# A change to a kernel

A Trainium2 kernel in Tile. Each change is traced through the code before it is run; then its result is given, and at the end why.

## The inputs

The reference program's inputs, by name, type and shape:

~~~text
L0_attn_x: float32 [4, 512, 256]
L0_attn_W_K: float32 [16, 128, 256]
L0_attn_W_Q: float32 [16, 128, 256]
L0_attn_W_V: float32 [16, 128, 256]
L0_attn_W_O: float32 [256, 2048]
L0_ffn_down_w: float32 [256, 128]
L0_ffn_down_b: float32 [128]
L0_ffn_up_w: float32 [128, 256]
L0_ffn_up_b: float32 [256]
L0_ffn_router_w: float32 [256, 8]
L0_ffn_router_b: float32 [8]
L0_ffn_shared_w1: float32 [128, 128]
L0_ffn_shared_b1: float32 [128]
L0_ffn_shared_w2: float32 [128, 128]
L0_ffn_shared_b2: float32 [128]
L0_ffn_core_w: float32 [256, 256]
L0_ffn_core_b: float32 [256]
L0_ffn_e0_w1: float32 [128, 128]
L0_ffn_e0_b1: float32 [128]
L0_ffn_e0_w2: float32 [128, 128]
L0_ffn_e0_b2: float32 [128]
L0_ffn_e1_w1: float32 [128, 256]
L0_ffn_e1_b1: float32 [256]
L0_ffn_e1_w2: float32 [256, 128]
L0_ffn_e1_b2: float32 [128]
L0_ffn_e2_w1: float32 [128, 384]
L0_ffn_e2_b1: float32 [384]
L0_ffn_e2_w2: float32 [384, 128]
L0_ffn_e2_b2: float32 [128]
L0_ffn_e3_w1: float32 [128, 512]
L0_ffn_e3_b1: float32 [512]
L0_ffn_e3_w2: float32 [512, 128]
L0_ffn_e3_b2: float32 [128]
L0_ffn_e4_w1: float32 [128, 128]
L0_ffn_e4_b1: float32 [128]
L0_ffn_e4_w2: float32 [128, 128]
L0_ffn_e4_b2: float32 [128]
L0_ffn_e5_w1: float32 [128, 256]
L0_ffn_e5_b1: float32 [256]
L0_ffn_e5_w2: float32 [256, 128]
L0_ffn_e5_b2: float32 [128]
L0_ffn_e6_w1: float32 [128, 384]
L0_ffn_e6_b1: float32 [384]
L0_ffn_e6_w2: float32 [384, 128]
L0_ffn_e6_b2: float32 [128]
L0_ffn_e7_w1: float32 [128, 512]
L0_ffn_e7_b1: float32 [512]
L0_ffn_e7_w2: float32 [512, 128]
L0_ffn_e7_b2: float32 [128]
L0_c: float32 [4, 256]
L0_wmod: float32 [256, 1536]
~~~

## The kernel

This version passes the check below. Parts that the changes do not touch are left out, as marked.

~~~python
from contextlib import ExitStack
import numpy as np
import concourse.bass as bass
import concourse.tile as tile
from concourse import mybir
from concourse.bass import ts
from concourse.masks import make_causal_mask, make_identity
# ... lines 8 to 13 stand in the diff
PSUM = bass.MemoryType.PSUM
P = 128
B, S, D = 4, 512, 256
H, DH = 16, 128
NT = S // P
DC = D // P
HG = 4
NG = H // HG
L = 128
HID = (128, 256, 384, 512, 128, 256, 384, 512)
E = len(HID)
# ... lines 25 to 30 stand in the diff
U_W1, U_W2, U_LAST, U_CORE, U_DOWN = 0, 5, 10, 11, 12
UP_AT = 2 * P
C_B1, C_B2, C_DOWN = 0, NCH + 1, NCH + 1 + E + 1
C_END = C_DOWN + 1
R_UP, R_CORE, R_ROUTER, R_COST, R_DESC = 0, D, 2 * D, 2 * D + E, 2 * D + 2 * E
R_END = R_DESC + E
E_AT = (256, 0, 384, 768)
E_STEP = 384
E_END = 1280
R = 32
NB = P // R
PAIR_AT = (0, 4, 7, 9)
PAIRS = 10
# ... lines 44 to 49 stand in the diff
    tc: tile.TileContext,
    x: bass.AP,
    wqk: bass.AP,
    wv: bass.AP,
    wo: bass.AP,
    wf: bass.AP,
    router: bass.AP,
    cols: bass.AP,
    rows: bass.AP,
    c_t: bass.AP,
    wmod: bass.AP,
    out: bass.AP,
):
    nc = tc.nc
    const = ctx.enter_context(tc.tile_pool(name="const", bufs=1))
    work = ctx.enter_context(tc.tile_pool(name="work", bufs=2))
    small = ctx.enter_context(tc.tile_pool(name="small", bufs=2))
    psum = ctx.enter_context(tc.tile_pool(name="psum", bufs=2, space=PSUM))
    dram = ctx.enter_context(tc.tile_pool(name="dram", bufs=1, space=bass.MemoryType.DRAM))
    def mm3(o, w, m, start: bool, stop: bool):
        (wh, wl), (mh, ml) = w, m
        nc.tensor.matmul(o, lhsT=wl, rhs=mh, start=start, stop=False)
        nc.tensor.matmul(o, lhsT=wh, rhs=ml, start=False, stop=False)
        nc.tensor.matmul(o, lhsT=wh, rhs=mh, start=False, stop=stop)
    def f32(a: bass.AP) -> bass.AP:
# ... lines 75 to 88 stand in the diff
    def load_x(b: int):
# ... lines 90 to 96 stand in the diff
        nc.sync.dma_start(st, src)
        if tag == "wu":
            u = const.tile([P, 2, 512], F32R, tag=tag, name=nm, bufs=10)
        else:
            u = work.tile([P, 2, 512], F32R, tag=tag, name=nm)
# ... lines 102 to 135 stand in the diff
    nc.vector.memset(mask[:, : NT - 1, :], 0.0)
    make_causal_mask(nc, mask[:, NT - 1, :], mask_val=MASKED)
    maskf = mask.rearrange("p t k -> p (t k)")
    def spread(k: int, n: int) -> bass.AP:
        return ident[:n, k : k + 1].to_broadcast([n, P])
    sc_e = small.tile([P, DC, B], F32, tag="silu_e", name="sc_e")
    nc.scalar.activation(sc_e, cT, AF.Exp, scale=-1.0)
    sc_d = small.tile([P, DC, B], F32, tag="silu_d", name="sc_d")
    nc.vector.tensor_scalar(sc_d, sc_e, 1.0, None, ALU.add)
    sc_r = small.tile([P, DC, B], F32, tag="silu_r", name="sc_r")
# ... lines 146 to 187 stand in the diff
            pg, lhsT=spread(b, B), rhs=gates[:, which, :], start=True, stop=True
        )
        t = const.tile([P, D], F32, tag=f"gate{b}", name=f"gate_{b}_{which}")
        nc.scalar.copy(t, pg)
        return t
    def normed(b: int, which: int):
        st = small.tile([P, NT, 6], F32, tag="st", name=f"st_{b}_{which}")
        mv = small.tile([P, NT, 2], F32, tag="mv", name=f"mv_{b}_{which}")
        for t in range(NT):
            nc.vector.bn_stats(st[:, t, :], xs[b][:, t, :])
# ... lines 198 to 212 stand in the diff
                xn[:, :, t, :],
                xs[b][:, t, :].rearrange("p (c d) -> p c d", c=DC),
                mv[:, t, 0:1],
                rstd[:, t : t + 1],
                ALU.subtract,
                ALU.mult,
            )
        return xn
    def modulated(b: int, which: int, xn):
        hF = xn.rearrange("p c t d -> p c (t d)")
        hi = const.tile([P, DC, S], F32R, tag=f"hTh{b}", name=f"hTh_{b}_{which}")
        lo = const.tile([P, DC, S], F32R, tag=f"hTl{b}", name=f"hTl_{b}_{which}")
        for c in range(DC):
# ... lines 226 to 297 stand in the diff
        tot = small.tile([P, NT], F32, tag="tot", name=f"tot_{b}_{h}", bufs=4)
        inv = small.tile([P, NT], F32, tag="inv", name=f"inv_{b}_{h}", bufs=4)
        for t in range(NT):
            n = (t + 1) * P
            ps = psum.tile([P, S], F32, tag="sc", name=f"ps_{b}_{h}_{t}")
            if t == 0:
                nc.tensor.matmul(ps[:, :n], lhsT=q[0], rhs=k[0], start=True, stop=True)
            else:
                at = ts(t - 1, P)
                mm3(ps[:, :n], (q[1][:, at], q[2][:, at]), (k[1][:, :n], k[2][:, :n]), True, True)
            et = e[:, E_AT[t] : E_AT[t] + n]
            nc.vector.tensor_tensor_reduce(
                out=et,
                in0=ps[:, :n],
                in1=maskf[:, S - n :],
                scale=-SCALE,
                scalar=BIG,
                op0=ALU.add,
                op1=ALU.min,
                accum_out=nm[:, t : t + 1],
            )
# ... lines 319 to 329 stand in the diff
        to = tb.rearrange("p i (n r) -> p n i r", r=R)
        nc.vector.transpose(to[:, 0], blocks[:, E_AT[0] // P])
        for c in range(NT):
            t = max(c, 1)
            n = NT - t
            first = PAIR_AT[c] + t - c
            at, step = E_AT[t] // P + c, E_STEP // P
            nc.vector.transpose(
                to[:, first : first + n], blocks[:, at : at + (n - 1) * step + 1 : step]
            )
        moved = dram.tile([NB, R, NB, X], F32, tag="moved", name=f"moved_{b}_{h}")
# ... lines 341 to 344 left out
        aT = work.tile([P, NB, X], F32, tag="aT", name=f"aT_{b}_{h}", bufs=3)
        nc.sync.dma_start(aT, moved.rearrange("i s a x -> (i s) a x"))
        return aT
    def parted(b: int, h: int, aT):
        hi = work.tile([P, NB, X_LAST], F32R, tag="aTh", name=f"aTh_{b}_{h}")
        full = aT[:, :, :X_LAST]
        nc.scalar.copy(hi, full)
        lo = full.bitcast(F32R)
        rest(nc.gpsimd, lo, full, hi)
        return hi, lo, aT[:, :, X_LAST:]
    def mixed(b: int, h: int, aT):
        hi, lo, last = aT
        vh, vl, vf = vs[b, h // 2]
        d = ts(h % 2, DH)
        pz = psum.tile([P, NB, NT, R], F32, tag="av", name=f"pz_{b}_{h}", bufs=1)
        for c in range(NT - 1):
            s = slice(PAIR_AT[c] * R, PAIR_AT[c + 1] * R)
            mm3(pz[:, :, c:, :], (vh[:, c, d], vl[:, c, d]), (hi[:, :, s], lo[:, :, s]), c == 0, False)
        nc.tensor.matmul(pz[:, :, NT - 1, :], lhsT=vf[:, d], rhs=last, start=False, stop=True)
        zh = work.tile([P, S], F32R, tag="zh", name=f"zh_{b}_{h}", bufs=3)
        zl = work.tile([P, S], F32R, tag="zl", name=f"zl_{b}_{h}", bufs=3)
        by_block = "p (t a r) -> p a t r"
        nc.scalar.copy(zh.rearrange(by_block, a=NB, r=R), pz)
        rest(
            nc.vector,
            zl.rearrange(by_block, a=NB, r=R),
            pz,
            zh.rearrange(by_block, a=NB, r=R),
        )
        return zh, zl
    def pair(a: bass.AP) -> bass.AP:
        return a.unsqueeze(1).to_broadcast([P, 2, a.shape[-1]])
    outs: dict[tuple[int, int], list] = {}
    def project_out(b: int, h: int, z):
        g, j = h // HG, h % HG
        if j == 0:
            outs[b, g] = [
                psum.tile([P, 2, D], F32, tag=f"po{u}", name=f"po_{b}_{g}_{u}", bufs=1)
                for u in range(NT // 2)
            ]
        for u, po in enumerate(outs[b, g]):
            for t in range(2):
                tok = ts(2 * u + t, P)
                mm3(
                    po[:, t, :],
                    (z[0][:, tok], z[1][:, tok]),
                    part(wo_u[h // 2], (h % 2) * D, D),
                    j == 0 and t == 0,
                    j == HG - 1 and t == 1,
                )
            if j == HG - 1:
                tmp = work.tile([P, 2, D], F32, tag="tmp", name=f"tmp_{b}_{g}_{u}")
                nc.vector.tensor_tensor(tmp, po, pair(gate_a[b]), ALU.mult)
                xu = xs[b][:, 2 * u : 2 * u + 2, :]
                nc.gpsimd.tensor_tensor(xu, xu, tmp, ALU.add)
    def each(a: bass.AP) -> bass.AP:
# ... lines 401 to 423 stand in the diff
        nc.scalar.activation(lg, lg, AF.Exp)
        nc.vector.tensor_reduce(sm, lg, AX.X, ALU.add)
        nc.vector.reciprocal(sm, sm)
        nc.vector.tensor_tensor(lg, lg, each(sm), ALU.mult)
        def top(nm):
            m, s, first, hot = t2("m" + nm), t3("s" + nm), t2("f" + nm), t3("h" + nm)
            nc.vector.tensor_reduce(m, lg, AX.X, ALU.max)
            nc.vector.tensor_tensor(s, lg, each(m), ALU.is_equal)
            nc.vector.tensor_tensor(s, s, row(R_DESC), ALU.mult)
            nc.vector.tensor_reduce(first, s, AX.X, ALU.max)
            nc.vector.tensor_tensor(hot, s, each(first), ALU.is_equal)
# ... lines 435 to 440 left out
        nc.scalar.activation(g2, g2, AF.Exp)
        nc.vector.tensor_scalar(g1, g2, 1.0, None, ALU.add)
        nc.vector.reciprocal(g1, g1)
        nc.vector.tensor_mul(g2, g2, g1)
        nc.vector.tensor_tensor(hot1, hot1, each(g1), ALU.mult)
        nc.vector.tensor_tensor(hot2, hot2, each(g2), ALU.mult)
        nc.vector.tensor_tensor(hot1, hot1, hot2, ALU.add)
        gt = small.tile([P, NT, 2, E], F32, tag="r_gt", name=f"r_gt_{b}", bufs=B)
        hi = gt[:, :, 0, :].bitcast(F32R)
        nc.vector.tensor_copy(hi, hot1)
        rest(nc.vector, gt[:, :, 1, :], hot1, hi)
        return gt
# ... lines 453 to 462 stand in the diff
    ]
# ... lines 464 to 492 stand in the diff
            else:
                start_batch(b + 1)
        if b == 0 and h < HG:
            if h + 2 < HG:
                wqk_u[h + 2] = load_unit(wqk[h + 2], f"wqk{h + 2}")
            if h == 0:
# ... lines 499 to 506 stand in the diff
        waiting.append((b, h, turned(b, h, e)))
        if b == B - 1 and h + HG < H:
            wqk_u[h + HG] = load_unit(wqk[h + HG], f"wqk{h + HG}")
            if h % 2 == 0:
                wv_u[(h + HG) // 2] = load_unit(wv[(h + HG) // 2], f"wv{(h + HG) // 2}")
        if b == 0 and h >= HG and h % 2 == 0:
# ... lines 513 to 534 stand in the diff
        )
    def w2(i: int):
# ... lines 537 to 626 stand in the diff
                    rhs=gT,
                    start=True,
                    stop=True,
                )
                spreads[e] = work.tile([P, S], F32, tag="tmp", name=f"spread_{b}_{e}")
# ... lines 632 to 684 stand in the diff
    a = {k.removeprefix("L0_"): np.asarray(v) for k, v in inputs.items()}
    def chunked(w):
        return w.reshape(-1, P, w.shape[1]).transpose(1, 0, 2).reshape(P, -1)
    def heads(w):
        return w.reshape(H, DH, DC, P).transpose(0, 3, 2, 1)
    q, k, v = (heads(a[f"attn_W_{n}"]) for n in "QKV")
    firsts = [a[f"ffn_e{e}_w1"] for e in range(E)] + [a["ffn_shared_w1"]]
    seconds = [a[f"ffn_e{e}_w2"] for e in range(E)] + [a["ffn_shared_w2"]]
    b1s = [a[f"ffn_e{e}_b1"] for e in range(E)] + [a["ffn_shared_b1"]]
    b2s = [a[f"ffn_e{e}_b2"] for e in range(E)] + [a["ffn_shared_b2"]]
    w1 = np.concatenate(firsts, axis=1)
    w2 = np.concatenate([chunked(w) for w in seconds], axis=1)
# ... lines 697 to 734 left out
    arrays, args = {}, []
    for name, v in packed.items():
        v = np.ascontiguousarray(v)
        arrays[f"in_{name}"] = v
        args.append(
            nc.dram_tensor(
# ... lines 741 to 748 left out
~~~

## The check

Each version is built for the chip and then run in the instruction-level simulator with its race detector on. The run must end, and the outputs must be finite and agree with the reference within bounds. A version can fail by a data race, a semaphore race, a deadlock, NaN or inf, wrong values, a read of memory that it has not written, or a refusal by the build. The simulator fills memory that was never written with NaN and refuses most reads of bytes that still belong to an earlier tile. Tile gives a tile its slot at its first write; tiles of one tag take their slots in the order in which the code first writes them, while other ready work may be reordered; a deadlock over slots is found when the kernel is built. The race detector takes semaphore waits and drains, with what follows from them, as order. Queue order serves between TensorE's matmuls and transposes, except in the row-tile case below; on another engine it does not order a compute instruction's write after an earlier compute instruction's read, whatever the distance. It also counts as data races, when nothing orders them, two engines on one PSUM bank and 32-partition quadrant, reads included; two matmuls from different row tiles of one tiling mode into one bank and quadrant; and two Pool instructions in which different Q7 cores both read or both write the same 16 partitions, the cores being counted from each operand's start partition. A wait on an engine's compute instruction covers its earlier compute instructions. Most reads of SBUF or PSUM bytes last written under another tensor's name are refused, padding included.

## Change 1, to the kernel above

~~~diff
--- before.py
+++ after.py
@@ -8,6 +8,7 @@
 from concourse._compat import with_exitstack
 F32 = mybir.dt.float32
 F32R = mybir.dt.float32r
+I32 = mybir.dt.int32
 AF = mybir.ActivationFunctionType
 ALU = mybir.AluOpType
 AX = mybir.AxisListType
@@ -25,6 +26,7 @@
 NCH = sum(HID) // P
 COST_LAMBDA = 1e-07
 LN_EPS = 1e-05
+RSQRT_BITS = float(0x5F3759DF)
 SCALE = 1.0 / DH**0.5
 MASKED = -1e10
 BIG = 3e38
@@ -44,6 +46,14 @@
 X = PAIRS * R
 X_LAST = PAIR_AT[NT - 1] * R
 LAG = 3
+LATE_UNITS = (
+    (3, "wu", 0),
+    (U_CORE, "T", 2),
+    (8, "wu", 4),
+    (4, "wu", 4),
+    (9, "aTh", 5),
+    (U_LAST, "aTh", 6),
+)
 @with_exitstack
 def adaln_attention_moe_kernel(
     ctx: ExitStack,
@@ -75,14 +85,9 @@
         return a.bitcast(F32)
     def rest(eng, lo, full, hi):
         eng.tensor_tensor(lo, full, f32(hi), ALU.subtract)
+    ctx.enter_context(tc.manual_schedule(engines={mybir.EngineType.PE}))
     cT = const.tile([P, DC, B], F32, tag="cT", name="cT")
     nc.sync.dma_start(cT, c_t.rearrange("(c p) b -> p c b", p=P))
-    wm = {}
-    for n in range(3):
-        for c in range(DC):
-            tag = ("zh", "zl")[c]
-            wm[n, c] = work.tile([P, 512], F32, tag=tag, name=f"wmod_{n}_{c}", bufs=3)
-            nc.sync.dma_start(wm[n, c], wmod[ts(c, P), ts(n, 512)])
     xs = []
     for b in range(B):
         xs.append(const.tile([P, NT, D], F32, tag=f"x{b}", name=f"x{b}"))
@@ -90,7 +95,13 @@
         nc.sync.dma_start(
             xs[b], x[b * S : (b + 1) * S, :].rearrange("(t p) d -> p t d", p=P)
         )
-    def load_unit(src: bass.AP, nm: str, early: bool = False, tag: str = "wu"):
+    wm = {}
+    def load_wm(n: int):
+        for c in range(DC):
+            tag = ("zh", "zl")[c]
+            wm[n, c] = work.tile([P, 512], F32, tag=tag, name=f"wmod_{n}_{c}", bufs=3)
+            nc.sync.dma_start(wm[n, c], wmod[ts(c, P), ts(n, 512)])
+    def load_unit(src: bass.AP, nm: str, early: bool = False, tag: str = "wu", seen=None):
         st = work.tile([P, 512], F32, tag="stage", name=f"st_{nm}")
         n = src.shape[-1]
         st = st[:, :n]
@@ -102,34 +113,65 @@
         hi, lo = u[:, 0, :n], u[:, 1, :n]
         if early:
             nc.scalar.copy(hi, st)
-            rest(nc.vector, lo, st, hi)
         else:
             nc.gpsimd.tensor_scalar(hi, st, 1.0, 1.0, ALU.mult, ALU.mult)
-            rest(nc.gpsimd, lo, st, hi)
+        rest(nc.gpsimd, lo, st, hi)
+        if seen:
+            seen(st)
         return hi, lo
     def part(u, at: int, n: int):
         return u[0][:, at : at + n], u[1][:, at : at + n]
+    later: dict[int, list] = {}
     wqk_u: dict[int, tuple] = {}
     wv_u: dict[int, tuple] = {}
     wo_u: dict[int, tuple] = {}
     wf_u: dict[int, tuple] = {}
-    def load_wf(u: int, tag: str = "wu"):
+    gb1 = const.tile([P, NCH], F32, tag="gb1", name="gb1")
+    cpart = const.tile([P, NCH], F32, tag="cpart", name="cpart")
+    def constant_part(u: int, st: bass.AP):
+        i = (u - U_W2) * 4
+        pc = psum.tile([P, 4], F32, tag="pj", name=f"pc_{u}", bufs=3)
+        for k in range(4):
+            nc.tensor.matmul(
+                pc[:, k : k + 1],
+                lhsT=st[:, ts(k, P)],
+                rhs=gb1[:, i + k : i + k + 1],
+                start=True,
+                stop=True,
+            )
+        nc.vector.tensor_copy(cpart[:, i : i + 4], pc)
+    def load_wf(u: int, tag: str = "wu", at: int | None = None):
+        def constant(st):
+            if at is None:
+                constant_part(u, st)
+            else:
+                later.setdefault(at, []).append((constant_part, u, st))
         wf_u[u] = load_unit(
-            wf[:, u * 512 : min((u + 1) * 512, wf.shape[1])], f"wf{u}", tag=tag
+            wf[:, u * 512 : min((u + 1) * 512, wf.shape[1])],
+            f"wf{u}",
+            tag=tag,
+            seen=constant if U_W2 <= u < U_LAST else None,
         )
+    ct = const.tile([P, C_END], F32, tag="cols", name="cols")
+    nc.gpsimd.dma_start(ct, cols)
+    b1 = ct[:, C_B1:C_B2]
+    nc.scalar.activation(gb1, b1[:, :NCH], AF.Gelu)
     load_x(0)
+    load_wm(0)
     wv_u[0] = load_unit(wv[0], "wv0", True)
     wqk_u[0] = load_unit(wqk[0], "wqk0", True)
+    load_wm(1)
+    load_wm(2)
     wqk_u[1] = load_unit(wqk[1], "wqk1", True)
     for b in range(1, B):
         load_x(b)
-    ct = const.tile([P, C_END], F32, tag="cols", name="cols")
-    nc.gpsimd.dma_start(ct, cols)
     rt = const.tile([P, R_END], F32, tag="rows", name="rows")
     nc.gpsimd.dma_start(rt, rows.partition_broadcast(P))
     router_w = const.tile([P, DC, E], F32, tag="router", name="router")
     nc.gpsimd.dma_start(router_w, router.rearrange("p (c n) -> p c n", n=E))
-    b1 = ct[:, C_B1:C_B2]
+    rw = const.tile([P, DC, 2, E], F32R, tag="rw", name="rw")
+    nc.vector.tensor_copy(rw[:, :, 0, :], router_w)
+    rest(nc.vector, rw[:, :, 1, :], router_w, rw[:, :, 0, :])
     ident = const.tile([P, P], F32, tag="ident", name="ident")
     make_identity(nc, ident)
     mask = const.tile([P, NT, P], F32, tag="mask", name="mask")
@@ -146,42 +188,43 @@
     nc.vector.reciprocal(sc_r, sc_d)
     sc = small.tile([P, DC, B], F32, tag="silu", name="sc")
     nc.vector.tensor_mul(sc, cT, sc_r)
-    modr = []
-    for n in range(3):
-        pm = psum.tile([P, 512], F32, tag="pj", name=f"pm_{n}", bufs=3)
-        for c in range(DC):
-            nc.tensor.matmul(
-                pm[:B, :],
-                lhsT=sc[:, c, :],
-                rhs=wm[n, c],
-                start=(c == 0),
-                stop=(c == DC - 1),
-            )
-        modr.append(work.tile([B, 512], F32, tag="kl" if n else "kh", name=f"modr_{n}"))
-        nc.vector.tensor_copy(modr[n], pm[:B, :])
-    def mod_cols(f: int, n: int) -> bass.AP:
-        return modr[f // 512][:, f % 512 : f % 512 + n]
-    pt = psum.tile([P, 8, B], F32, tag="pj", name="pt_mod", bufs=3)
-    firsts = [0, P, D, D + P, 3 * D, 3 * D + P, 4 * D, 4 * D + P]
-    for i, f in enumerate(firsts):
-        nc.tensor.transpose(pt[:, i, :], mod_cols(f, P), ident[:B, :B])
+    def mod_w(c: int, f: int, n: int) -> bass.AP:
+        return wm[f // 512, c][:, f % 512 : f % 512 + n]
     modT = const.tile([P, 8, B], F32, tag="modT", name="modT")
-    for i in (0, 4):
-        nc.vector.tensor_copy(modT[:, i : i + 2, :], pt[:, i : i + 2, :])
-        nc.vector.tensor_scalar(
-            modT[:, i + 2 : i + 4, :], pt[:, i + 2 : i + 4, :], 1.0, None, ALU.add
-        )
+    def modulation(which: int):
+        pt = psum.tile([P, 4, B], F32, tag="pj", name=f"pt_mod_{which}", bufs=3)
+        for i in range(4):
+            for c in range(DC):
+                nc.tensor.matmul(
+                    pt[:, i, :],
+                    lhsT=mod_w(c, 3 * D * which + i * P, P),
+                    rhs=sc[:, c, :],
+                    start=(c == 0),
+                    stop=(c == DC - 1),
+                )
+        m = modT[:, 4 * which : 4 * which + 4, :]
+        nc.vector.tensor_copy(m[:, :2, :], pt[:, :2, :])
+        nc.vector.tensor_scalar(m[:, 2:, :], pt[:, 2:, :], 1.0, None, ALU.add)
     gates = const.tile([B, 2, D], F32, tag="gates", name="gates")
-    for i, f in enumerate((2 * D, 5 * D)):
-        g = mod_cols(f, D)
-        sgn = work.tile([B, D], F32, tag="tmp", name=f"g_sgn_{i}")
+    def make_gates():
+        pm = psum.tile([B, 2, D], F32, tag="pj", name="pm", bufs=3)
+        for i in range(2):
+            for c in range(DC):
+                nc.tensor.matmul(
+                    pm[:, i, :],
+                    lhsT=sc[:, c, :],
+                    rhs=mod_w(c, (3 * i + 2) * D, D),
+                    start=(c == 0),
+                    stop=(c == DC - 1),
+                )
+        g = work.tile([B, 2, D], F32, tag="kh", name="g_raw")
+        nc.scalar.copy(g, pm)
+        sgn = work.tile([B, 2, D], F32, tag="kl", name="g_sgn")
         nc.vector.tensor_scalar(sgn, g, 0.0, 2.0, ALU.is_ge, ALU.mult)
-        mag = work.tile([B, D], F32, tag="tmp", name=f"g_mag_{i}")
+        mag = work.tile([B, 2, D], F32, tag="tmp", name="g_mag")
         nc.vector.tensor_scalar(mag, g, -1.0, None, ALU.mult)
         nc.vector.scalar_tensor_tensor(mag, mag, 0.25, g, op0=ALU.max, op1=ALU.max)
-        nc.vector.scalar_tensor_tensor(
-            gates[:, i, :], sgn, 1.0, mag, op0=ALU.subtract, op1=ALU.mult
-        )
+        nc.vector.scalar_tensor_tensor(gates, sgn, 1.0, mag, op0=ALU.subtract, op1=ALU.mult)
     def gate_rows(b: int, which: int):
         pg = psum.tile([P, D], F32, tag="pj", name=f"pg_{b}_{which}", bufs=3)
         nc.tensor.matmul(
@@ -198,15 +241,18 @@
             nc.vector.bn_aggr(mv[:, t, :], st[:, t, :])
         ve = small.tile([P, NT], F32, tag="ve", name=f"ve_{b}_{which}")
         nc.vector.tensor_scalar(ve, mv[:, :, 1], LN_EPS, None, ALU.add)
-        r0 = small.tile([P, NT], F32, tag="r0", name=f"r0_{b}_{which}")
-        nc.scalar.activation(r0, ve, AF.Ln)
-        nc.scalar.activation(r0, r0, AF.Exp, scale=-0.5)
-        nt = small.tile([P, NT], F32, tag="nt", name=f"nt_{b}_{which}")
-        nc.vector.tensor_mul(nt, r0, r0)
-        nc.vector.tensor_mul(nt, nt, ve)
-        nc.vector.tensor_scalar(nt, nt, -0.5, 1.5, ALU.mult, ALU.add)
-        rstd = small.tile([P, NT], F32, tag="rstd", name=f"rstd_{b}_{which}")
-        nc.vector.tensor_mul(rstd, r0, nt)
+        half = small.tile([P, NT], I32, tag="half", name=f"half_{b}_{which}")
+        nc.vector.tensor_scalar(half, ve.bitcast(I32), 1, None, ALU.logical_shift_right)
+        bits = small.tile([P, NT], I32, tag="bits", name=f"bits_{b}_{which}")
+        nc.vector.tensor_scalar(bits, half, -1.0, RSQRT_BITS, ALU.mult, ALU.add)
+        rstd = bits.bitcast(F32)
+        for i in range(3):
+            nt = small.tile([P, NT], F32, tag="nt", name=f"nt_{b}_{which}_{i}")
+            nc.vector.tensor_mul(nt, rstd, rstd)
+            nc.vector.scalar_tensor_tensor(nt, nt, -0.5, ve, op0=ALU.mult, op1=ALU.mult)
+            to = small.tile([P, NT], F32, tag="rstd", name=f"rstd_{b}_{which}_{i}")
+            nc.vector.scalar_tensor_tensor(to, nt, 1.5, rstd, op0=ALU.add, op1=ALU.mult)
+            rstd = to
         xn = work.tile([P, DC, NT, P], F32, tag="xn", name=f"xn_{b}_{which}", bufs=1)
         for t in range(NT):
             nc.vector.tensor_scalar(
@@ -226,72 +272,71 @@
             ptr = psum.tile([P, S], F32, tag="pj", name=f"ptn_{b}_{which}_{c}", bufs=3)
             for t in range(NT):
                 nc.tensor.transpose(ptr[:, ts(t, P)], xn[:, c, t, :], ident)
-            nc.vector.tensor_scalar(
-                hF[:, c, :],
-                ptr,
-                modT[:, 4 * which + 2 + c, b : b + 1],
-                modT[:, 4 * which + c, b : b + 1],
-                ALU.mult,
-                ALU.add,
-            )
+            scale = modT[:, 4 * which + 2 + c, b : b + 1]
+            shift = modT[:, 4 * which + c, b : b + 1]
+            if c:
+                nc.scalar.activation(hF[:, c, :], ptr, AF.Identity, bias=shift, scale=scale)
+            else:
+                nc.vector.tensor_scalar(hF[:, c, :], ptr, scale, shift, ALU.mult, ALU.add)
             nc.scalar.copy(hi[:, c, :], hF[:, c, :])
             rest(nc.vector, lo[:, c, :], hF[:, c, :], hi[:, c, :])
-        return hF, hi, lo
+        return hi, lo
     hT: dict[int, tuple] = {}
     gate_a: dict[int, bass.AP] = {}
     vs: dict[tuple[int, int], tuple] = {}
     xns: dict[tuple[int, int], bass.AP] = {}
     def norm_batch(b: int, which: int):
         xns[b, which] = normed(b, which)
+    def gate_attention(b: int):
+        gate_a[b] = gate_rows(b, 0)
     def start_batch(b: int):
-        hT[b] = modulated(b, 0, xns[b, 0])[1:]
-        gate_a[b] = gate_rows(b, 0)
-    def values(b: int, pr: int):
+        hT[b] = modulated(b, 0, xns[b, 0])
+    def values(b: int, pr: int, u: int):
         hh, hl = hT[b]
-        vh = work.tile([P, NT - 1, 2 * DH], F32R, tag="vh", name=f"vh_{b}_{pr}", bufs=3)
-        vl = work.tile([P, NT - 1, 2 * DH], F32R, tag="vl", name=f"vl_{b}_{pr}", bufs=3)
-        vf = work.tile([P, 2 * DH], F32, tag="vf", name=f"vf_{b}_{pr}", bufs=3)
-        for u in range(NT // 2):
-            pv = psum.tile([P, 2, 2 * DH], F32, tag="pj", name=f"pv_{b}_{pr}_{u}", bufs=3)
-            for t in range(2):
-                tok = ts(2 * u + t, P)
-                for c in range(DC):
-                    mm3(
-                        pv[:, t, :],
-                        (hh[:, c, tok], hl[:, c, tok]),
-                        part(wv_u[pr], c * 2 * DH, 2 * DH),
-                        c == 0,
-                        c == DC - 1,
-                    )
-            n = 2 if u == 0 else 1
-            s = slice(2 * u, 2 * u + n)
-            nc.scalar.copy(vh[:, s, :], pv[:, :n, :])
-            rest(nc.vector, vl[:, s, :], pv[:, :n, :], vh[:, s, :])
-            if u:
-                nc.scalar.copy(vf, pv[:, 1, :])
-        vs[b, pr] = vh, vl, vf
-    def project(b: int, h: int):
-        hh, hl = hT[b]
-        got = []
-        for w, nm in enumerate("qk"):
-            pp = psum.tile([P, S], F32, tag="pj", name=f"p{nm}_{b}_{h}", bufs=3)
+        if u == 0:
+            vs[b, pr] = (
+                work.tile([P, NT - 1, 2 * DH], F32R, tag="vh", name=f"vh_{b}_{pr}", bufs=3),
+                work.tile([P, NT - 1, 2 * DH], F32R, tag="vl", name=f"vl_{b}_{pr}", bufs=3),
+                work.tile([P, 2 * DH], F32, tag="vf", name=f"vf_{b}_{pr}", bufs=3),
+            )
+        vh, vl, vf = vs[b, pr]
+        pv = psum.tile([P, 2, 2 * DH], F32, tag="pj", name=f"pv_{b}_{pr}_{u}", bufs=3)
+        for t in range(2):
+            tok = ts(2 * u + t, P)
             for c in range(DC):
                 mm3(
-                    pp,
-                    part(wqk_u[h], (DC * w + c) * DH, DH),
-                    (hh[:, c, :], hl[:, c, :]),
+                    pv[:, t, :],
+                    (hh[:, c, tok], hl[:, c, tok]),
+                    part(wv_u[pr], c * 2 * DH, 2 * DH),
                     c == 0,
                     c == DC - 1,
                 )
-            f = 0 if w else P
-            first = work.tile([P, P], F32, tag=f"{nm}f", name=f"{nm}f_{b}_{h}")
-            hi = work.tile([P, S - f], F32R, tag=f"{nm}h", name=f"{nm}h_{b}_{h}")
-            lo = work.tile([P, S - f], F32R, tag=f"{nm}l", name=f"{nm}l_{b}_{h}")
-            nc.scalar.copy(first, pp[:, :P])
-            nc.scalar.copy(hi, pp[:, f:])
-            rest(nc.vector, lo, pp[:, f:], hi)
-            got.append((first, hi, lo))
-        return got
+        n = 2 if u == 0 else 1
+        s = slice(2 * u, 2 * u + n)
+        nc.scalar.copy(vh[:, s, :], pv[:, :n, :])
+        rest(nc.vector, vl[:, s, :], pv[:, :n, :], vh[:, s, :])
+        if u:
+            nc.scalar.copy(vf, pv[:, 1, :])
+    def project(b: int, h: int, w: int):
+        hh, hl = hT[b]
+        nm = "qk"[w]
+        pp = psum.tile([P, S], F32, tag="pj", name=f"p{nm}_{b}_{h}", bufs=3)
+        for c in range(DC):
+            mm3(
+                pp,
+                part(wqk_u[h], (DC * w + c) * DH, DH),
+                (hh[:, c, :], hl[:, c, :]),
+                c == 0,
+                c == DC - 1,
+            )
+        f = 0 if w else P
+        first = work.tile([P, P], F32, tag=f"{nm}f", name=f"{nm}f_{b}_{h}")
+        hi = work.tile([P, S - f], F32R, tag=f"{nm}h", name=f"{nm}h_{b}_{h}")
+        lo = work.tile([P, S - f], F32R, tag=f"{nm}l", name=f"{nm}l_{b}_{h}")
+        nc.scalar.copy(first, pp[:, :P])
+        nc.scalar.copy(hi, pp[:, f:])
+        rest(nc.vector, lo, pp[:, f:], hi)
+        return first, hi, lo
     def weights(b: int, h: int, q, k):
         e = work.tile([P, E_END], F32, tag="e", name=f"e_{b}_{h}")
         nm = small.tile([P, NT], F32, tag="nmax", name=f"nmax_{b}_{h}", bufs=4)
@@ -319,11 +364,10 @@
             nc.scalar.activation(
                 et, et, AF.Exp, bias=nm[:, t : t + 1], scale=-1.0, accum_out=tot[:, t : t + 1]
             )
-        nc.vector.reciprocal(inv, tot)
-        for t in range(NT):
-            et = e[:, E_AT[t] : E_AT[t] + (t + 1) * P]
-            nc.gpsimd.tensor_scalar(et, et, inv[:, t : t + 1], 1.0, ALU.mult, ALU.mult)
-        return e
+            one = slice(t, t + 1)
+            nc.vector.reciprocal(inv[:, one], tot[:, one])
+            nc.gpsimd.tensor_scalar(et, et, inv[:, one], 1.0, ALU.mult, ALU.mult)
+            yield e
     def turned(b: int, h: int, e):
         tb = work.tile([P, NB, X], F32, tag="T", name=f"T_{b}_{h}")
         blocks = e.rearrange("p (n i s) -> p n i s", i=NB, s=R)
@@ -401,23 +445,25 @@
         return a.unsqueeze(2).to_broadcast([P, NT, E])
     def row(at: int) -> bass.AP:
         return rt[:, at : at + E].unsqueeze(1).to_broadcast([P, NT, E])
-    def route(b: int, hF):
+    def route(b: int, h):
         def t3(nm):
             return small.tile([P, NT, E], F32, tag=f"r_{nm}", name=f"r_{nm}_{b}", bufs=1)
         def t2(nm):
             return small.tile([P, NT], F32, tag=f"r_{nm}", name=f"r_{nm}_{b}", bufs=1)
-        pl = psum.tile([P, NT, E], F32, tag="pj", name=f"pl_{b}", bufs=3)
+        pl = psum.tile([P, NT, 2, E], F32, tag="pj", name=f"pl_{b}", bufs=3)
+        parts = [(c, a) for c in range(DC) for a in h]
         for t in range(NT):
-            for c in range(DC):
+            for i, (c, a) in enumerate(parts):
                 nc.tensor.matmul(
-                    pl[:, t, :],
-                    lhsT=hF[:, c, ts(t, P)],
-                    rhs=router_w[:, c, :],
-                    start=(c == 0),
-                    stop=(c == DC - 1),
+                    pl[:, t].rearrange("p k e -> p (k e)"),
+                    lhsT=a[:, c, ts(t, P)],
+                    rhs=rw[:, c].rearrange("p k e -> p (k e)"),
+                    start=(i == 0),
+                    stop=(i == len(parts) - 1),
                 )
         lg, mx, sm = t3("lg"), t2("mx"), t2("sm")
-        nc.vector.tensor_tensor(lg, pl, row(R_ROUTER), ALU.add)
+        nc.vector.tensor_reduce(lg, pl.rearrange("p t k e -> p t e k"), AX.X, ALU.add)
+        nc.vector.tensor_tensor(lg, lg, row(R_ROUTER), ALU.add)
         nc.vector.tensor_tensor(lg, lg, row(R_COST), ALU.subtract)
         nc.vector.tensor_reduce(mx, lg, AX.X, ALU.max)
         nc.vector.tensor_tensor(lg, lg, each(mx), ALU.subtract)
@@ -453,10 +499,11 @@
     h2T: dict[int, tuple] = {}
     routed: dict[int, bass.AP] = {}
     def before_ffn(b: int):
-        hF, hi, lo = modulated(b, 1, xns[b, 1])
-        h2T[b] = hi, lo
-        routed[b] = route(b, hF)
+        h2T[b] = modulated(b, 1, xns[b, 1])
+    def choose(b: int):
+        routed[b] = route(b, h2T[b])
     norm_batch(0, 0)
+    modulation(0)
     start_batch(0)
     order = [
         (b, h) for g in range(NG) for b in range(B) for h in range(g * HG, (g + 1) * HG)
@@ -464,29 +511,27 @@
     N = len(order)
     waiting = []
     done = []
-    def project_next(n: int):
-        b, h = order[n]
-        if h % 2 == 0:
-            values(b, h // 2)
-        return project(b, h)
-    later: dict[int, list] = {}
     def finish(n: int, b: int, h: int, z):
         project_out(b, h, z)
         if h == H - 1:
             later.setdefault(n + 1, []).append((norm_batch, b, 1))
-            later.setdefault(n + 2, []).append((before_ffn, b))
+            later.setdefault(n + 3, []).append((before_ffn, b))
+            later.setdefault(n + 4, []).append((choose, b))
     def part_one(k: int):
         b, h, aT = waiting[k]
         waiting[k] = b, h, parted(b, h, aT)
-    qk = project_next(0)
+    b, h = order[0]
+    values(b, h // 2, 0)
+    q, k = project(b, h, 0), project(b, h, 1)
+    later[1] = [(make_gates,)]
+    for b in range(B):
+        later[2 + b] = [(gate_attention, b)]
+    later[2 + B] = [(modulation, 1)]
     for n, (b, h) in enumerate(order):
-        e = weights(b, h, *qk)
-        for f, *args in later.pop(n, ()):
-            f(*args)
-        if len(waiting) > 1:
-            part_one(-2)
-        if done:
-            finish(n, *done.pop())
+        scores = weights(b, h, q, k)
+        nb, nh = order[n + 1] if n + 1 < N else (None, None)
+        next(scores)
+        next(scores)
         if n < B * HG and n % HG < 2 and b + 1 < B:
             if n % HG == 0:
                 norm_batch(b + 1, 0)
@@ -499,8 +544,22 @@
                 wv_u[1] = load_unit(wv[1], "wv1")
             if h in (1, 2):
                 wo_u[h - 1] = load_unit(wo[h - 1], f"wo{h - 1}")
-        if n + 1 < N:
-            qk = project_next(n + 1)
+        if nb is not None:
+            q = project(nb, nh, 0)
+        next(scores)
+        if nb is not None:
+            k = project(nb, nh, 1)
+        e = next(scores)
+        for f, *args in later.pop(n, ()):
+            f(*args)
+        if len(waiting) > 1:
+            part_one(-2)
+        if h % 2 == 0:
+            values(b, h // 2, 1)
+        elif nb is not None:
+            values(nb, nh // 2, 0)
+        if done:
+            finish(n, *done.pop())
         if len(waiting) == LAG:
             db, dh, aT = waiting.pop(0)
             done.append((db, dh, mixed(db, dh, aT)))
@@ -513,22 +572,8 @@
             u = h // 2
             wo_u[u] = load_unit(wo[u], f"wo{u}")
         if b == B - 1 and h + HG >= H:
-            for u in ((U_DOWN, 0), (5,), (1, 6), (2,))[h + HG - H]:
-                load_wf(u)
-    for k in range(-2, 0):
-        part_one(k)
-    for n, w in enumerate(waiting, N):
-        for f, *args in later.pop(n, ()):
-            f(*args)
-        finish(n, *done.pop())
-        done.append((*w[:2], mixed(*w)))
-    n = N + len(waiting)
-    finish(n, *done.pop())
-    for k in sorted(later):
-        for f, *args in later[k]:
-            f(*args)
-    for u, tag in ((7, "wu"), (3, "wu"), (8, "wu"), (4, "wu"), (9, "e"), (U_LAST, "e"), (U_CORE, "T")):
-        load_wf(u, tag)
+            for u in ((U_DOWN, 0), (1, 5), (6,), (2, 7))[h + HG - H]:
+                load_wf(u, at=n + 1)
     def w1(i: int):
         return part(wf_u[U_W1 + i // 4], (i % 4) * P, P) if i < NCH else part(
             wf_u[U_LAST], 0, P
@@ -537,90 +582,134 @@
         return part(wf_u[U_W2 + i // 4], (i % 4) * P, P) if i < NCH else part(
             wf_u[U_LAST], P, P
         )
-    gb1 = const.tile([P, NCH], F32, tag="gb1", name="gb1")
-    nc.scalar.activation(gb1, b1[:, :NCH], AF.Gelu)
-    gb1s = const.tile([P, NCH, 2], F32R, tag="gb1s", name="gb1s")
-    nc.vector.tensor_copy(gb1s[:, :, 0], gb1)
-    rest(nc.vector, gb1s[:, :, 1], gb1, gb1s[:, :, 0])
     chunks = [(e, c) for e, n in enumerate(HID) for c in range(n // P)]
-    pc = psum.tile([P, E, 2], F32, tag="pj", name="pc", bufs=3)
-    for i, (e, c) in enumerate(chunks):
-        for k, w in enumerate(w2(i)):
-            nc.tensor.matmul(
-                pc[:, e, :],
-                lhsT=w,
-                rhs=gb1s[:, i, :],
-                start=(c == 0 and k == 0),
-                stop=(c == HID[e] // P - 1 and k == 1),
-            )
     cexp = const.tile([P, E], F32, tag="cexp", name="cexp")
-    nc.vector.tensor_reduce(cexp, pc, AX.X, ALU.add)
-    csum = small.tile([P, 2], F32, tag="csum", name="csum")
-    nc.vector.tensor_reduce(csum[:, 0:1], cexp, AX.X, ALU.add)
-    nc.vector.tensor_reduce(csum[:, 1:2], ct[:, C_B2 : C_B2 + E], AX.X, ALU.add)
     cvec = const.tile([P, 1], F32, tag="cvec", name="cvec")
-    nc.vector.tensor_tensor(cvec, csum[:, 0:1], csum[:, 1:2], ALU.add)
-    nc.vector.scalar_tensor_tensor(
-        cvec, ct[:, C_B2 + E : C_B2 + E + 1], 0.1, cvec, op0=ALU.mult, op1=ALU.add
-    )
+    def constant_of(e: int):
+        i = chunks.index((e, 0))
+        nc.vector.tensor_reduce(
+            cexp[:, e : e + 1], cpart[:, i : i + HID[e] // P], AX.X, ALU.add
+        )
+    def constant_of_all():
+        csum = small.tile([P, 2], F32, tag="csum", name="csum", bufs=1)
+        nc.vector.tensor_reduce(csum[:, 0:1], cexp, AX.X, ALU.add)
+        nc.vector.tensor_reduce(csum[:, 1:2], ct[:, C_B2 : C_B2 + E], AX.X, ALU.add)
+        nc.vector.tensor_tensor(cvec, csum[:, 0:1], csum[:, 1:2], ALU.add)
+        nc.vector.scalar_tensor_tensor(
+            cvec, ct[:, C_B2 + E : C_B2 + E + 1], 0.1, cvec, op0=ALU.mult, op1=ALU.add
+        )
     both = const.tile([2 * E, E], F32R, tag="both", name="both")
     nc.vector.tensor_tensor(both, ident[: 2 * E, :E], ident[: 2 * E, E : 2 * E], ALU.add)
     obias = rt[:, R_UP:R_CORE]
     nc.vector.tensor_tensor(obias, rt[:, R_UP:R_CORE], rt[:, R_CORE:R_ROUTER], ALU.add)
-    def ffn(b: int):
+    def before_chunks(b: int):
         hh, hl = h2T[b]
         pd = psum.tile([P, S], F32, tag="pj", name=f"pd_{b}", bufs=3)
         for c in range(DC):
             mm3(pd, part(wf_u[U_DOWN], c * L, L), (hh[:, c, :], hl[:, c, :]), c == 0, c == DC - 1)
-        gf = work.tile([P, S], F32, tag="stage", name=f"gf_{b}")
+        gf = work.tile([P, S], F32, tag="e", name=f"gf_{b}")
         nc.scalar.activation(gf, pd, AF.Gelu, bias=ct[:, C_DOWN : C_DOWN + 1])
         ghh = work.tile([P, S], F32R, tag="vh", name=f"ghh_{b}", bufs=3)
         ghl = work.tile([P, S], F32R, tag="vl", name=f"ghl_{b}", bufs=3)
         nc.vector.tensor_copy(ghh, gf)
         rest(nc.vector, ghl, gf, ghh)
-        hF = work.tile([P, DC, S], F32, tag="T", name=f"h2F_{b}")
-        gxh = work.tile([P, DC, S], F32R, tag="aTh", name=f"gxh_{b}")
-        gxl = work.tile([P, DC, S], F32R, tag="aT", name=f"gxl_{b}", bufs=3)
-        for c in range(DC):
-            nc.gpsimd.tensor_tensor(hF[:, c, :], f32(hh[:, c, :]), f32(hl[:, c, :]), ALU.add)
-            nc.scalar.activation(hF[:, c, :], hF[:, c, :], AF.Gelu)
-            nc.gpsimd.tensor_scalar(gxh[:, c, :], hF[:, c, :], 1.0, 1.0, ALU.mult, ALU.mult)
-            rest(nc.gpsimd, gxl[:, c, :], hF[:, c, :], gxh[:, c, :])
         pgt = psum.tile([2 * E, NT, P], F32, tag="pj", name=f"pgt_{b}", bufs=3)
         for t in range(NT):
             nc.tensor.transpose(
                 pgt[:, t, :], routed[b][:, t].rearrange("p k e -> p (k e)"), ident
             )
-        gT = work.tile([2 * E, S], F32R, tag="kh", name=f"gT_{b}")
+        gT = work.tile([2 * E, S], F32R, tag="stage", name=f"gT_{b}")
         nc.vector.tensor_copy(gT, pgt.rearrange("e t p -> e (t p)"))
+        return ghh, ghl, gT
+    prepared: dict[int, tuple] = {}
+    def ffn(b: int):
+        hh, hl = h2T[b]
+        if b == 0:
+            prepared[b] = before_chunks(b)
+        ghh, ghl, gT = prepared[b]
         oacc = work.tile([P, S], F32, tag="kh", name=f"oacc_{b}")
         waiting = []
         accs = {}
+        spreads = {}
+        shared = (NCH, E, 0, 1)
+        order = [(i, e, c, HID[e] // P) for i, (e, c) in enumerate(chunks)]
+        order = [shared, *order] if b else [*order, shared]
+        last = order[-1][1]
+        mixed_out = []
         def second(i, e, c, n, act):
             if c == 0:
-                accs[e] = psum.tile([P, S], F32, tag=f"po{e % 2}", name=f"acc_{b}_{e}", bufs=1)
-            mm3(accs[e], w2(i), act, c == 0, c == n - 1)
+                accs[e] = psum.tile(
+                    [P, S],
+                    F32,
+                    tag=f"po{e % 2}" if b else "pj",
+                    name=f"acc_{b}_{e}",
+                    bufs=1 if b else 3,
+                )
+            acc = accs[e]
+            mm3(acc, w2(i), act, c == 0, c == n - 1)
             if c < n - 1:
                 return
+            if b == 0 and e < E:
+                constant_of(e)
+            if e == last:
+                oF = work.tile([P, S], F32, tag="kl", name=f"oF_{b}")
+                oh = work.tile([P, S], F32R, tag="kh", name=f"oh_{b}")
+                ol = work.tile([P, S], F32R, tag="kl", name=f"ol_{b}")
+                mixed_out.extend((oh, ol))
+                pieces = 2 if b == B - 1 else 1
+                for k in range(pieces):
+                    s = slice(k * S // pieces, (k + 1) * S // pieces)
+                    if e == E:
+                        nc.vector.scalar_tensor_tensor(
+                            oF[:, s], acc[:, s], 0.1, oacc[:, s], op0=ALU.mult, op1=ALU.add
+                        )
+                    else:
+                        nc.vector.scalar_tensor_tensor(
+                            oF[:, s],
+                            acc[:, s],
+                            cexp[:, e : e + 1],
+                            spreads[e][:, s],
+                            op0=ALU.subtract,
+                            op1=ALU.mult,
+                        )
+                        nc.vector.tensor_tensor(oF[:, s], oF[:, s], oacc[:, s], ALU.add)
+                    nc.vector.tensor_copy(oh[:, s], oF[:, s])
+                    rest(nc.vector, ol[:, s], oF[:, s], oh[:, s])
+                return
             if e == E:
-                nc.vector.scalar_tensor_tensor(
-                    oacc, accs[e], 0.1, oacc, op0=ALU.mult, op1=ALU.add
-                )
+                nc.vector.tensor_scalar(oacc, acc, 0.1, cvec, ALU.mult, ALU.add)
                 return
             to = oacc
-            if e:
+            if e or b:
                 to = work.tile([P, S], F32, tag="kl", name=f"part_{b}_{e}")
             nc.vector.scalar_tensor_tensor(
-                to, accs[e], cexp[:, e : e + 1], spreads[e], op0=ALU.subtract, op1=ALU.mult
-            )
-            if e:
+                to, acc, cexp[:, e : e + 1], spreads[e], op0=ALU.subtract, op1=ALU.mult
+            )
+            if e or b:
                 nc.gpsimd.tensor_tensor(oacc, oacc, to, ALU.add)
-        spreads = {}
-        for i in range(NCH + 1):
-            e, c = chunks[i] if i < NCH else (E, 0)
-            n = HID[e] // P if i < NCH else 1
+            if b == 0 and e == E - 1:
+                constant_of_all()
+                nc.gpsimd.tensor_scalar(oacc, oacc, cvec, 1.0, ALU.add, ALU.mult)
+        gxh = work.tile([P, DC, S], F32R, tag="aT", name=f"gxh_{b}", bufs=3)
+        gxl = work.tile([P, DC, S], F32R, tag="aT", name=f"gxl_{b}", bufs=3)
+        def rest_of_inputs():
+            hF = work.tile([P, DC, S], F32, tag="T", name=f"h2F_{b}")
+            for c in range(DC):
+                nc.gpsimd.tensor_tensor(hF[:, c, :], f32(hh[:, c, :]), f32(hl[:, c, :]), ALU.add)
+                nc.scalar.activation(hF[:, c, :], hF[:, c, :], AF.Gelu)
+                nc.gpsimd.tensor_scalar(gxh[:, c, :], hF[:, c, :], 1.0, 1.0, ALU.mult, ALU.mult)
+                rest(nc.gpsimd, gxl[:, c, :], hF[:, c, :], gxh[:, c, :])
+        def gate_outputs():
+            gate_b = gate_rows(b, 1)
+            gbias = work.tile([P, D], F32, tag="vf", name=f"gbias_{b}", bufs=3)
+            nc.gpsimd.tensor_tensor(gbias, obias, gate_b, ALU.mult)
+            for u in range(NT // 2):
+                xu = xs[b][:, 2 * u : 2 * u + 2, :]
+                nc.gpsimd.tensor_tensor(xu, xu, pair(gbias), ALU.add)
+            return gate_b
+        for k, (i, e, c, n) in enumerate(order):
             if e < E and c == 0:
-                psp = psum.tile([P, S], F32, tag="av", name=f"psp_{b}_{e}", bufs=1)
+                psp = psum.tile([P, S], F32, tag="pj", name=f"psp_{b}_{e}", bufs=3)
                 nc.tensor.matmul(
                     psp,
                     lhsT=both[:, e : e + 1].to_broadcast([2 * E, P]),
@@ -632,53 +721,97 @@
                 nc.scalar.copy(spreads[e], psp)
             ph = psum.tile([P, S], F32, tag="sc", name=f"ph_{b}_{i}")
             mm3(ph, w1(i), (ghh, ghl), True, True)
-            if len(waiting) == 2:
-                second(*waiting.pop(0))
-            hid = work.tile([P, S], F32, tag="stage", name=f"hid_{b}_{i}")
+            hid = work.tile(
+                [P, S], F32, tag="xn" if b and k % 3 == 2 else "e", name=f"hid_{b}_{i}",
+                bufs=1 if b and k % 3 == 2 else 2,
+            )
             nc.scalar.activation(hid, ph, AF.Gelu, bias=b1[:, i : i + 1])
-            ah = work.tile([P, S], F32R, tag="zh", name=f"ah_{b}_{i}", bufs=3)
-            al = work.tile([P, S], F32R, tag="zl", name=f"al_{b}_{i}", bufs=3)
+            at = "v" if k % 4 == 3 else "z"
+            ah = work.tile([P, S], F32R, tag=f"{at}h", name=f"ah_{b}_{i}", bufs=3)
+            al = work.tile([P, S], F32R, tag=f"{at}l", name=f"al_{b}_{i}", bufs=3)
             nc.vector.tensor_copy(ah, hid)
             rest(nc.vector, al, hid, ah)
+            if len(waiting) == 3:
+                second(*waiting.pop(0))
             waiting.append((i, e, c, n, (ah, al)))
-        for w in waiting:
-            second(*w)
-        oF = work.tile([P, S], F32, tag="kl", name=f"oF_{b}")
-        nc.scalar.activation(oF, oacc, AF.Identity, bias=cvec)
-        oh = work.tile([P, S], F32R, tag="zh", name=f"oh_{b}", bufs=3)
-        ol = work.tile([P, S], F32R, tag="zl", name=f"ol_{b}", bufs=3)
-        nc.vector.tensor_copy(oh, oF)
-        rest(nc.vector, ol, oF, oh)
-        gate_b = gate_rows(b, 1)
+            if k == 8:
+                rest_of_inputs()
+            if k == 14:
+                gate_b = gate_outputs()
+            if k == 16 and b + 1 < B:
+                prepared[b + 1] = before_chunks(b + 1)
+            yield
+        second(*waiting.pop(0))
+        pys = []
         for u in range(NT // 2):
-            py = psum.tile([P, 2, D], F32, tag="pj", name=f"py_{b}_{u}", bufs=3)
+            pys.append(psum.tile([P, 2, D], F32, tag="pj", name=f"py_{b}_{u}", bufs=3))
             for t in range(2):
                 tok = ts(2 * u + t, P)
                 for c in range(DC):
                     mm3(
-                        py[:, t, :],
+                        pys[u][:, t, :],
                         (gxh[:, c, tok], gxl[:, c, tok]),
                         part(wf_u[U_CORE], c * D, D),
-                        c == 0,
+                        c == 0 and t == 0,
                         False,
                     )
+            second(*waiting.pop(0))
+        yield
+        oh, ol = mixed_out
+        for u, py in enumerate(pys):
+            y = work.tile([P, 2, D], F32, tag="tmp", name=f"y_{b}_{u}")
+            xu = xs[b][:, 2 * u : 2 * u + 2, :]
+            r0 = b * S + 2 * u * P
+            for t in range(2):
+                tok = ts(2 * u + t, P)
                 mm3(
-                    py[:, t, :],
-                    (oh[:, tok], ol[:, tok]),
-                    part(wf_u[U_LAST], UP_AT, D),
-                    False,
-                    True,
+                    py[:, t, :], (oh[:, tok], ol[:, tok]), part(wf_u[U_LAST], UP_AT, D), False, t == 1
                 )
-            y = work.tile([P, 2, D], F32, tag="tmp", name=f"y_{b}_{u}")
-            nc.vector.tensor_tensor(y, py, pair(obias), ALU.add)
-            nc.vector.tensor_tensor(y, y, pair(gate_b), ALU.mult)
-            nc.gpsimd.tensor_tensor(y, y, xs[b][:, 2 * u : 2 * u + 2, :], ALU.add)
-            r0 = b * S + 2 * u * P
-            nc.sync.dma_start(
-                out[r0 : r0 + 2 * P, :].rearrange("(t p) d -> p t d", p=P), y
-            )
-    for b in range(B):
-        ffn(b)
+            if b < B - 1:
+                nc.vector.tensor_tensor(y, py, pair(gate_b), ALU.mult)
+                nc.gpsimd.tensor_tensor(y, y, xu, ALU.add)
+                nc.sync.dma_start(
+                    out[r0 : r0 + 2 * P, :].rearrange("(t p) d -> p t d", p=P), y
+                )
+            else:
+                for t in range(2):
+                    nc.vector.tensor_tensor(y[:, t, :], py[:, t, :], gate_b, ALU.mult)
+                    nc.vector.tensor_tensor(y[:, t, :], y[:, t, :], xu[:, t, :], ALU.add)
+                    nc.sync.dma_start(out[r0 + t * P : r0 + (t + 1) * P, :], y[:, t, :])
+        yield
+    def all_ffn():
+        before = None
+        for b in range(B):
+            f = ffn(b)
+            for i in range(NCH + 2):
+                next(f)
+                yield
+                if i == 3 and before:
+                    next(before)
+                    yield
+            before = f
+        next(before)
+        yield
+    part_one(-2)
+    steps = all_ffn()
+    n = N
+    going = True
+    while going:
+        for f, *args in later.pop(n, ()):
+            f(*args)
+        if done:
+            finish(n, *done.pop())
+        if waiting:
+            db, dh, aT = waiting.pop(0)
+            done.append((db, dh, mixed(db, dh, aT)))
+        if n == N:
+            part_one(-1)
+        for u, tag, at in LATE_UNITS:
+            if at == n - N:
+                load_wf(u, tag, n + 1)
+        for _ in range(2 if n - N <= LAG else 3):
+            going = next(steps, True) is None
+        n += 1
 def kernel(**inputs):
     import concourse.bacc as _bacc
     from concourse.bass_utils import run_bass_kernel_spmd as _run
~~~

### Trace

**Step 1. Inventory.**
- Constants: `I32`, `RSQRT_BITS` and `LATE_UNITS`.
- `manual_schedule` keeps TensorE in code order.
- `wm` loads move into `load_wm`, tags zh/zl. `load_unit` gains `seen`. Its early `rest` moves to gpsimd.
- `constant_part` fills `cpart` through a pj bank. `gb1`, `ct` and `rw` move or appear.
- `modulation(1)`, `make_gates` and `gate_attention` are deferred, using pj, kh, kl and tmp.
- rstd now comes from integer bits and three Newton rounds.
- `values` and `project` are split. `weights` becomes a generator.
- `route` uses the F32R parts, with `pl` as [P,4,2,8].
- The tail becomes a `while` that interleaves `finish`, late loads and `ffn` steps. `ffn` retags hid, ah, gT, gx, acc, psp and the outputs.

**Step 2. wm and the zh slots.** `modulation(0)` reads columns 0..511, so `wm[0,*]`. `make_gates` (n=1) reads 512..767 and 1280..1535. `modulation(1)` reads 768..1279 and stands in `later[6]`. So two of three zh slots stay busy until n=6, while `mixed` starts at n=3. Does TensorE lock up? At n=3 zh_0_0 takes the slot of `wm[0,0]`. At n=4 `finish` precedes `mixed`, so zh_0_0 is read and freed before zh_0_1 is needed; n=5 is alike. Slots come from a free pool, so one circulating slot suffices.

**Step 3. Gates and modulation.** `pm` is [4,2,256] fp32 = 2048 B, one bank. Its two groups run one after the other, so the second `start` clears bits only and the first sum's data stay. `pt` is the same. `g_raw` needs a kh slot at n=1: kh_0_2 is written, and kh_0_1 frees after the fourth `next(scores)`, which precedes `make_gates`. `gate_a[0]` is made at n=2, first needed at the `finish` of head 3, n=7. `modT`'s upper half is made at n=6, needed at n=58.

**Step 4. rstd.** The shift works on raw bits, and -1·half + magic is fp32 arithmetic. The Trainium skill (VectorE scalar operands page) says integers are exact only below 2^24, so the guess is rounded by tens of units. Each round gives r·(1.5 − 0.5·v·r²): `nt·-0.5·ve`, then `(nt+1.5)·rstd`. Three rounds from about 3% error reach fp32 level. The tag `rstd` alternates two slots, and each round reads only the one before it.

**Step 5. Heads.** n=0: scores t0,t1, q of head 1, t2, k of head 1, t3, then `values(0,0,1)`. `vs[0,0]` is complete before `mixed` at n=3. For pair p, vh is first written at 2p−1 and last read at 2p+4. Pair p+3 begins at 2p+5, so three slots hold. `part_one(-2)` at n=3 prepares head 1, while head 0 was prepared at n=2. At n=63 it prepares 61. Before the while it is 62, and at n=64 after the pop it is 63. `mixed` 61, 62, 63 run at n=64, 65, 66, each prepared.

**Step 6. Router.** `rw` [P,2,2,8] gives 16 moving columns. Four matmuls (two chunks by hi and lo) accumulate per t. The reduction over k adds both router parts, completing the product. Each t closes its group before the next start.

**Step 7. Weight units.** By n=63 the wu tag holds 12,0,1,5,6,2,7 plus wo6 and wo7, nine. Unit 3 at n=64 is the tenth. Units 8 and 4 at n=68 need wo6/wo7, the latter last read by `finish(63)` at n=67. Core takes T at n=66; 9 and 10 take aTh at n=69 and 70, after `mixed(63)` at n=66. Steps: k=0,1 at n=64, 2,3 at 65, up to 7 at 67; then 8–10, 11–13, 14–16, 17–19. Unit 3 is first used at k=12 (n=69), 4 at k=16 (n=70), 8 by second(12) at k=15, 9 by second(16) at k=19, 10 at k=20. All are loaded earlier.

**Step 8. Stage slots.** `gT_0` holds one of two from n=64. st_wf8 then holds the other until `constant_part(8)` at n=69, so st_wf4 waits. Does TensorE need unit 4 before that? Only at k=16, n=70, so no cycle. st_wf9 is released at n=70, then st_wf10. `gT_1` at k=16 follows psp_0_7, the last read of `gT_0`. `cpart` columns: unit 5 at n=62, 6 at 63, 7 at 64, 8 at 69, 9 at 70; `constant_of(6)` needs unit 8 at second(15), k=18. Written first.

**Step 9. ah/al and hid slots.** At k four ah are live, k−3..k, and one has k%4==3, leaving three in zh. During n=65, zh62, ah0 and ah1 fill it; ah2 waits for second(0) at k=3, which needs only ah0. At k=4, ah4 waits for ah1, read by second(1) in the same trip. ghh_0, ah3 and pair 31 share vh's three slots. At k=16, ghh_1, ghh_0 and ah15 fill it; ah19 follows second(15) at k=18. For b≥1 `xn` is free, since batch 3's `before_ffn` ran at n=70.

**Step 10. pj banks.** In batch 0 acc is in pj as well. At k=3 psp_2 waits for spread_0, read after second(0); acc_0_0 takes a second bank, so that proceeds. At k=13 psp_6 waits for spread_4, acc_4 takes another, and psp_5 frees after second(9) at k=12. At the end: acc_7, pys0, pys1, then acc_8 once acc_7 is read. Three are enough.

**Step 11. The delayed end.** After trip 3 of batch 1, y_0_0 needs a tmp slot while spread_1_0 and spread_1_1 hold both, and pys hold two pj banks. spread_1_0 is read after second(item 1) at k=4. TensorE before it: the last py matmuls (no y needed), psp_1_2 into the third bank, ph_4, second into po0. None of that TensorE work waits on y, and VectorE is not held to code order. Then y_0_0, y_0_1 and spread_1_2 follow in tag order; the next pj request is k=7. `ol_0` is freed by the py matmuls before part_1_0 needs kl.

**Step 12. py bits.** `start` is true only at c=0,t=0. The PSUM page says a matmul without `first_mm` overwrites where the bit is clear, so t=1 columns begin clean. The last matmuls add with `start=False`. No other tile shares the bank meanwhile.

**Step 13. Arithmetic and counts.** Batch 0: e=0 writes `oacc`, others add, `cvec` is added at e=7, shared is last. Later batches: 0.1·acc + cvec first, e=7 last in `oF`. Same sum. `gate_outputs` folds obias·gate into xs after the norms of that batch. Each `ffn` yields 21+1 times, matching `NCH + 2`, then once for the end. Banks: sc 2, av 1, po 2, pj 3 = 8. SBUF growth is about a hundred bytes; the total cannot be formed.

**Step 14. Weighing.** No fault found. The riskiest access is y_0_0 in tmp with two spreads live, closed by `if len(waiting) == 3: second(*waiting.pop(0))` at k=4. The remaining risk is a slot cycle under fixed TensorE order. The forecast is a pass.

Verdict before the run: it passes the check (chance of passing: 80 in 100).

### Result

The version passed the check.

## Why change 1 passed

A near version deadlocked:

~~~text
DeadlockException: Deadlock detected!
Tile gf_0_8546 (needed by I-8547, InstActivation from kernel.py::611) is waiting for a slot of tag 'aTh' of pool 'work' (bufs=2); all of that tag's slots are held by aTh_3_13_8472, aTh_3_14_8536.
Tile st_wf3_8652 (needed by I-8653, InstDMACopy from kernel.py::108) is waiting for a slot of tag 'stage' of pool 'work' (bufs=2); all of that tag's slots are held by gT_0_8557, st_wf7_8526.
If the tiles on a line above must be live at the same time, raise bufs= for their tag or give some of them another tag.
  line 875, in kernel: with tile.TileContext(nc, schedule_with_timeline_sim=True) as tc:
~~~

From that version to this one (the hunks that bear on the fault; 4 others are left out):

~~~diff
--- before.py
+++ after.py
@@ -49,9 +49,9 @@
 LATE_UNITS = (
     (3, "wu", 0),
-    (9, "e", 1),
-    (U_LAST, "e", 1),
     (U_CORE, "T", 2),
     (8, "wu", 4),
     (4, "wu", 4),
+    (9, "aTh", 5),
+    (U_LAST, "aTh", 6),
 )
 @with_exitstack
@@ -608,5 +608,5 @@
         for c in range(DC):
             mm3(pd, part(wf_u[U_DOWN], c * L, L), (hh[:, c, :], hl[:, c, :]), c == 0, c == DC - 1)
-        gf = work.tile([P, S], F32, tag="aTh", name=f"gf_{b}")
+        gf = work.tile([P, S], F32, tag="e", name=f"gf_{b}")
         nc.scalar.activation(gf, pd, AF.Gelu, bias=ct[:, C_DOWN : C_DOWN + 1])
         ghh = work.tile([P, S], F32R, tag="vh", name=f"ghh_{b}", bufs=3)
@@ -721,5 +723,5 @@
             mm3(ph, w1(i), (ghh, ghl), True, True)
             hid = work.tile(
-                [P, S], F32, tag="xn" if b and k % 3 == 2 else "aTh", name=f"hid_{b}_{i}",
+                [P, S], F32, tag="xn" if b and k % 3 == 2 else "e", name=f"hid_{b}_{i}",
                 bufs=1 if b and k % 3 == 2 else 2,
             )
@@ -793,5 +796,6 @@
     steps = all_ffn()
     n = N
-    for _ in steps:
+    going = True
+    while going:
         for f, *args in later.pop(n, ()):
             f(*args)
~~~

The place that could most easily have broken is the first `ffn` step in the tail. TensorE keeps code order there (`manual_schedule(engines={mybir.EngineType.PE})`), and `ph` for the first chunk needs `ghh`, which is made from `gf_0`. So the slot of `gf_0` must not depend on a later TensorE instruction.

`gf = work.tile([P, S], F32, tag="e", name=f"gf_{b}")` keeps this right. The `e` tiles are last read by the VectorE transposes in `turned`, issued before the tail.

The near version put `gf` in `aTh`. It also drove the tail by `for _ in steps:`, which advances the generator once before the loop body. `aTh_3_13` and `aTh_3_14` are freed only by `mixed`, whose matmuls stood behind that step's TensorE work. This is the message's first line. `st_wf7` waits for `constant_part` in the body and `gT_0` for its `psp` matmuls, so `st_wf3` waits too.

Changing only the loop would not free it (not run): after `mixed` of head 13, `part_one(-1)` takes the slot, and heads 14 and 15 hold both. `hid` moves to `e` as well. Units 9 and `U_LAST` leave `e` for `aTh` at 5 and 6, after `mixed` of the last head at 2. The rule is slot release plus fixed TensorE order, shown by code and message.

On a chip. No chip run of this version is shown, and a pass in the simulator leaves that open.

The trace in hindsight. The forecast was right, but the trace did not examine the nearest failure. Recounts of steps 5, 7, 8, 9, 10, 11 and 13 agree with the code: `mixed` at n=64 to 66, units 3, 4, 8, 9 and 10 before use, 22 yields plus one.

Step 9 is headed "ah/al and hid slots" yet follows only the `xn` share of hid; the `e` slots of `gf_0` and `hid` are left untested. Step 14 ranks `y_0_0` as the riskiest, while the near run points at `gf_0`. Steps 5 and 7 time `mixed` and the `aTh` loads, which shows why `aTh` would be the wrong tag, but no step states that the `e` tiles are released by the transposes in `turned`. Step 13 left the SBUF total open; the pass settles that, and the doubt about a slot cycle under fixed TensorE order.

To carry over. When one engine is held to code order and tiles are retagged across a phase boundary, list for each tile's first write who still holds that tag. Check that at least one slot it can take is released by work that does not stand behind this tile's consumer on the ordered engine, counting that `for _ in generator` runs a step before its body.
